# A change to a kernel

A Trainium2 kernel in raw Bass. Each change is traced through the code before it is run; then its result is given, and at the end why.

## The inputs

From the reference program:

~~~python
kernel_name = 'mk_adaln_d1_jaxref_r4_6d898b'
~~~

The reference program's inputs, by name, type and shape:

~~~text
L0_attn_x: float32 [2, 2048, 256]
L0_attn_qkv_w: float32 [768, 256]
L0_attn_qkv_b: float32 [768]
L0_attn_proj_w: float32 [256, 256]
L0_attn_proj_b: float32 [256]
L0_ffn_gate_w: float32 [8, 256]
L0_ffn_gate_b: float32 [8]
L0_ffn_expert_bias: float32 [8]
L0_ffn_w1: float32 [8, 256, 1024]
L0_ffn_b1: float32 [8, 1024]
L0_ffn_w2: float32 [8, 1024, 256]
L0_ffn_b2: float32 [8, 256]
L0_c: float32 [2, 256]
L0_wmod: float32 [256, 1536]
~~~

## The kernel

This version passes the check below. Parts that the changes do not touch are left out, as marked.

~~~python
from contextlib import ExitStack
import numpy as np
import concourse.bass as bass
from concourse import mybir
ALU = mybir.AluOpType
ACT = mybir.ActivationFunctionType
AX = mybir.AxisListType.X
F32 = mybir.dt.float32
F32R = mybir.dt.float32r
I32 = mybir.dt.int32
U32 = mybir.dt.uint32
P = 128
B, N, D = 2, 2048, 256
# ... lines 14 to 24 left out
CH = 512
CHUNKS = N // CH
STEPS = UNITS * CHUNKS
# ... lines 28 to 31 left out
AHEAD = 2
class Ctx:
    pass
def open_sem(ctx, nc, stage):
    return lambda name: ctx.enter_context(nc.semaphore(f"{stage}_{name}"))
def open_mem(ctx, nc, stage):
    sb = lambda name, shape, dt=F32: ctx.enter_context(nc.sbuf_tensor(f"{stage}_{name}", shape, dt))
    ps = lambda name, shape, dt=F32: ctx.enter_context(nc.psum_tensor(f"{stage}_{name}", shape, dt))
    return sb, ps
def setup(nc, g):
    with ExitStack() as ctx:
        sem = open_sem(ctx, nc, "set")
        sb, ps = open_mem(ctx, nc, "set")
# ... lines 45 to 50 left out
        psm = [ps(f"psm{b}", [P, 6 * D]) for b in range(B)]
# ... lines 52 to 73 left out
        def _(act):
            act.wait_ge(s_c, 16)
            nc.scalar.activation(cs[:, 0, :], cT[:].rearrange("p k b -> p (k b)"), ACT.Exp, scale=-1.0).then_inc(s_exp, 1)
# ... lines 77 to 144 left out
def qkv_stage(nc, g):
    with ExitStack() as ctx:
        sem = open_sem(ctx, nc, "qkv")
        sb, ps = open_mem(ctx, nc, "qkv")
# ... lines 149 to 159 left out
        hi = [sb(f"hi{i}", [P, 4, CH], F32R) for i in range(2)]
        lo = [sb(f"lo{i}", [P, 4, CH], F32R) for i in range(2)]
        pst = [ps(f"pst{i}", [P, KD, P]) for i in range(2)]
        psq = [ps(f"psq{i}", [P, 1024]) for i in range(2)]
        psr = [ps(f"psr{i}", [P, 4, P]) for i in range(2)]
# ... lines 165 to 170 left out
        def _(sp):
# ... lines 172 to 186 left out
            with sp.Fori(0, B) as b:
                with sp.Fori(0, 2) as half:
                    m = 2 * b + half
                    for c in range(2):
                        sp.wait_ge(s_lo, GROUP * m + 4 * c + 4 + AHEAD)
                        sp.sem_inc(s_tick_sp)
                        cols = bass.ds(half * 2 * CH + c * CH, CH)
# ... lines 194 to 256 left out
        def _(dve):
            dve.wait_ge(s_par, 48)
            dve.sem_inc(s_lo, AHEAD)
# ... lines 260 to 272 left out
                        if r >= 2:
                            dve.wait_ge(s_rw, t - 1)
                        nc.vector.tensor_add(qk[:, r % 2, :], psq[r % 2][:, 0:2 * D], qb[:, 0:2 * D]).then_inc(s_qb, 1)
                        v = g.V[:].rearrange("p (b h) t e -> p b h t e", b=B)
                        nc.vector.tensor_add(
                            v[:, bass.ds(b, 1), :, bass.ds(8 * half + r, 1), :].rearrange("p o h u e -> p (o h u) e"),
                            psq[r % 2][:, 2 * D:3 * D].rearrange("p (h e) -> p h e", h=PAIRS),
                            qb[:, 2 * D:3 * D].rearrange("p (h e) -> p h e", h=PAIRS)).then_inc(s_vb, 1)
                    def rotate(r):
                        t = GROUP * m + r
                        src = qk[:, r % 2, :].rearrange("p (h e) -> p h e", h=2 * H)
                        dve.wait_ge(s_qb, t + 1)
                        nc.vector.tensor_mul(rc[:, r % 2, :].rearrange("p (h e) -> p h e", h=2 * H), src,
                                             tab[:, 0, bass.ds(8 * half + r, 1), :].to_broadcast([P, 2 * H, HD])).then_inc(s_rc, 1)
                        dve.wait_ge(s_rc, t + 1)
                        dve.wait_ge(s_rw, t + 1)
                        if r >= 2:
                            dve.wait_ge(s_rt, t - 1)
                        nc.vector.tensor_add(rq[:, r % 2, :], rc[:, r % 2, :], rw[:, r % 2, :]).then_inc(s_rq, 1)
                    def low_part(r):
                        t = GROUP * m + r
                        c, o = r // 4, (r % 4) * P
                        dve.wait_ge(s_hi, t + 1)
                        if r % 4 == 0:
                            dve.wait_ge(s_put[c], 64 * m + 16)
                        for q, scale in ((0, SCALE), (1, 1.0)):
                            last = nc.vector.scalar_tensor_tensor(
                                lo[c][:, 2 * q:2 * q + 2, o:o + P], psr[r % 2][:, 2 * q:2 * q + 2, :], scale,
                                hi[c][:, 2 * q:2 * q + 2, o:o + P].bitcast(F32), ALU.mult, ALU.subtract)
                        last.then_inc(s_lo, 1)
                    for k in range(GROUP + 2):
                        if k < GROUP:
                            normalise(k)
                        if 1 <= k <= GROUP:
                            add_bias(k - 1)
                            rotate(k - 1)
                        if k >= 2:
                            low_part(k - 2)
        @block.tensor
        def _(pe):
            pe.wait_ge(s_par, 48)
            with pe.Fori(0, T // GROUP) as m:
                def tiles_in(r):
                    t = GROUP * m + r
                    pe.wait_ge(s_hm, 2 * t + 2)
                    if r >= 2:
                        pe.wait_ge(s_hT, t - 1)
                    for k in range(KD):
                        last = nc.tensor.transpose(pst[r % 2][:, k, :], hm[:, r % 2, k * P:(k + 1) * P], g.ident[:])
                    last.then_inc(s_tr, 1)
                def project(r):
                    t = GROUP * m + r
                    pe.wait_ge(s_hT, t + 1)
                    if r >= 2:
                        pe.wait_ge(s_vb, t - 1)
                    for n0, n1 in ((0, 512), (512, QKV)):
                        for k in range(KD):
                            last = nc.tensor.matmul(psq[r % 2][:, n0:n1], hT[:, r % 2, k, :], wq[:, k, n0:n1],
                                                    start=k == 0, stop=k == KD - 1)
                    last.then_inc(s_q, 1)
                def tiles_out(r):
                    t = GROUP * m + r
                    pe.wait_ge(s_rq, t + 1)
                    pe.wait_ge(s_lo, t - 1 + AHEAD if r >= 2 else t - r + AHEAD)
                    for k in range(4):
                        last = nc.tensor.transpose(psr[r % 2][:, k, :], rq[:, r % 2, k * P:(k + 1) * P], g.ident[:])
                    last.then_inc(s_rt, 1)
                for k in range(GROUP + 2):
                    if k < GROUP:
                        tiles_in(k)
                    if 1 <= k <= GROUP:
                        project(k - 1)
                    if k >= 2:
                        tiles_out(k - 2)
def attention(nc, g):
    KT = N // P
    GROUPS = KT // 2
    EARLY = 2
    SLOTS = 8
    BODY = GROUP
# ... lines 353 to 358 stand in the diff
        sb, ps = open_mem(ctx, nc, "att")
        K = [sb(f"K{i}", [P, N], F32R) for i in range(2)]
        QM = [sb(f"QM{i}", [P, 2, CH], F32R) for i in range(2)]
        QE = [sb(f"QE{i}", [P, 2, CH], F32R) for i in range(2)]
        VU = [sb(f"VU{i}", [P, KT, 2, VW]) for i in range(2)]
        probs = sb("probs", [P, SLOTS, 2 * CH])
        mx = sb("mx", [P, 8, 4])
        m8 = sb("m8", [P, 8])
        mh = sb("mh", [P, 8], F32R)
        mt = sb("mt", [P, 4, P])
# ... lines 369 to 376 stand in the diff
        queries_in = [sem(f"queries_in{i}") for i in range(2)]
        queries_moved = sem("queries_moved")
        buffers_set = sem("buffers_set")
        sel_set = sem("sel_set")
        values_in = sem("values_in")
        max_products = sem("max_products")
        maxima = sem("maxima")
        chain = sem("chain")
        shifts_ready = sem("shifts_ready")
        shifts_turned = sem("shifts_turned")
        shifts_placed = sem("shifts_placed")
        scores = sem("scores")
        exps = sem("exps")
        pv_groups = sem("pv_groups")
        sums_out = sem("sums_out")
        gathered = sem("gathered")
        recips = sem("recips")
# ... lines 394 to 399 stand in the diff
            with eng.Fori(0, ITERS - 1) as it:
                body(it, False)
            body(ITERS - 1, True)
        @block.sync
        def _(sp):
            def hold(semaphore, value):
                sp.wait_ge(semaphore, value)
                sp.sem_inc(tick_sp)
            def rows(part, which, first, cols):
                return g.qkT[part][which, bass.ds(first, HD), cols]
            def load_keys(i, unit):
                for hh in range(2):
                    for at, part in ((0, 0), (16, 1), (34, 0)):
                        sp.dma_start(K[i][64 * hh + at:64 * hh + at + HD, :].bitcast(F32),
                                     rows(part, 1, unit * 2 * HD + HD * hh, slice(0, N))).then_inc(keys_in[i], 16)
            def load_queries(i, unit, c):
                for hh in range(2):
                    for at, part in ((0, 0), (16, 0), (34, 1)):
                        sp.dma_start(QM[i][64 * hh + at:64 * hh + at + HD, hh, :].bitcast(F32),
                                     rows(part, 0, unit * 2 * HD + HD * hh, slice(c * CH, (c + 1) * CH))
                                     ).then_inc(queries_in[i], 16)
            def move_queries(i):
                sp.dma_start(QE[i][:].bitcast(F32), QM[i][:].bitcast(F32)).then_inc(queries_moved, 16)
            hold(buffers_set, 8)
            load_keys(0, 0)
            load_queries(0, 0, 0)
            load_queries(1, 0, 1)
            load_keys(1, 1)
            hold(queries_in[0], 96)
            move_queries(0)
            hold(queries_moved, 16)
            hold(max_products, 32)
            load_queries(0, 0, 2)
            def body(it, last):
                for r in range(BODY):
                    s = BODY * it + r
                    if r % CHUNKS == 1 and not (last or r < CHUNKS):
                        hold(pv_groups, steps_done(s - 1))
                        load_keys(0, 2 * it + 2)
                    if not (last and r == BODY - 1):
                        n = (r + 1) // 2
                        hold(queries_in[(r + 1) % 2], 96 * (4 * it + n + 1))
                        hold(pv_groups, steps_done(s))
                        move_queries((r + 1) % 2)
                    if not (last and r >= BODY - 3):
                        hold(max_products, 32 * (s + 2))
                        hold(queries_moved, 16 * (s + 2))
                        n = r + 3
                        load_queries((r + 1) % 2, 2 * it + n // CHUNKS, n % CHUNKS)
                if not last:
                    hold(pv_groups, steps_done(BODY * it + BODY))
                    load_keys(1, 2 * it + 3)
            over_iterations(sp, body)
        @block.gpsimd
        def _(pool):
            for i in range(2):
                nc.gpsimd.memset(K[i][:].bitcast(F32), 1.0).then_inc(buffers_set, 1)
                nc.gpsimd.memset(QM[i][:].bitcast(F32), 0.0).then_inc(buffers_set, 1)
                nc.gpsimd.memset(VU[i][:], 0.0).then_inc(buffers_set, 1)
            nc.gpsimd.memset(mt[:], 0.0).then_inc(buffers_set, 1)
            nc.gpsimd.memset(sel[:], 0.0).then_inc(buffers_set, 1)
            pool.wait_ge(buffers_set, 8)
            for i in range(2):
                nc.gpsimd.memset(VU[i][:, :, :, HD:WIDTH], 1.0).then_inc(sel_set, 1)
            for hh in range(2):
                for par in range(2):
                    nc.gpsimd.affine_select(out=sel[:, hh, :], in_=sel[:, hh, :], compare_op=ALU.not_equal, fill=1.0,
                                            base=-32 * (2 * hh + par), pattern=[[-1, WIDTH]],
                                            channel_multiplier=1).then_inc(sel_set, 1)
                    pool.wait_ge(sel_set, 3 + 2 * hh + par)
            def load_values(i, unit):
                nc.gpsimd.tensor_copy(VU[i][:, :, :, 0:HD],
                                      g.V[:, bass.ds(unit, 1), :, :].rearrange("p o t (h e) -> p (o t) h e", h=2)
                                      ).then_inc(values_in, 1)
            load_values(0, 0)
            load_values(1, 1)
            def body(it, last):
                if last:
                    return
                for i in range(2):
                    pool.wait_ge(pv_groups, steps_done(BODY * it + CHUNKS * (i + 1)))
                    pool.sem_inc(tick)
                    load_values(i, 2 * it + 2 + i)
# ... lines 483 to 508 stand in the diff
                for qt in range(4):
# ... lines 510 to 516 stand in the diff
                for hh in range(2):
                    for par in range(2):
                        kt, quad = 2 * j + par, 2 * hh + par
                        last = nc.tensor.matmul(PV[32 * quad:32 * quad + VW, :], VU[r // CHUNKS][:, kt, hh, :],
                                                probs[:, kt % SLOTS, hh * CH:(hh + 1) * CH],
                                                start=j == 0, stop=j == GROUPS - 1, tile_position=(0, 32 * quad))
                last.then_inc(pv_groups, 1)
            def gather(s):
                pe.wait_ge(outputs, s + 1)
                pe.wait_ge(sums_out, s + 2)
                for qt in range(4):
                    last = nc.tensor.matmul(MISC[:, qt * 2 * WIDTH:(qt + 1) * 2 * WIDTH], sums[:, qt * P:(qt + 1) * P],
                                            sel[:].rearrange("p h e -> p (h e)"), start=True, stop=True)
                last.then_inc(gathered, 1)
# ... lines 531 to 564 stand in the diff
                        if j == GROUPS - 2 and not final:
                            turn_shifts(s + 1)
                        value_products(s, r, it, j)
                if not final:
                    pe.wait_ge(shifts_placed, 2 * s + 4)
                gather(s)
            over_iterations(pe, body)
        @block.scalar
        def _(act):
            def place_shifts(s, r):
                act.wait_ge(queries_moved, 16 * (s + 1))
                act.wait_ge(shifts_turned, s + 1)
                for hh in range(2):
                    at = slice(64 * hh + 32, 64 * hh + 34)
                    nc.scalar.copy(QE[r % 2][at, hh, :], MISC[at, :]).then_inc(shifts_placed, 1)
            act.sem_inc(exps, AHEAD)
            act.sem_inc(sums_out, 1)
            place_shifts(0, 0)
            def body(it, last):
# ... lines 584 to 596 stand in the diff
            over_iterations(act, body)
# ... lines 598 to 609 stand in the diff
                dve.wait_ge(chain, 3 * s + 1)
                nc.vector.tensor_scalar_mul(mh[:], m8[:], -1.0).then_inc(chain, 1)
                if not (isinstance(s, int) and s == 0):
                    dve.wait_ge(shifts_turned, s)
                dve.wait_ge(chain, 3 * s + 2)
                cols = mt[:].rearrange("p q (h c) -> p q h c", h=2)
                m = m8[:].rearrange("p (q h) -> p q h", h=2)
                top = mh[:].bitcast(F32).rearrange("p (q h) -> p q h", h=2)
                nc.vector.tensor_copy(cols[:, :, :, 32], top).then_inc(chain, 1)
                nc.vector.scalar_tensor_tensor(cols[:, :, :, 33], m, -1.0, top, ALU.mult, ALU.subtract
                                               ).then_inc(shifts_ready, 1)
            def normalise(s, it, r):
                dve.wait_ge(gathered, s + 2)
                src = MISC[:, 0:8 * WIDTH].rearrange("p (q h e) -> p q h e", q=4, h=2)
                nc.vector.reciprocal(rden[:], src[:, :, :, HD]).then_inc(recips, 1)
                dve.wait_ge(recips, s + 1)
                u = 2 * it + r // CHUNKS
                t0 = 4 * (r % CHUNKS)
                for hh in range(2):
                    last = nc.vector.tensor_mul(
                        g.O[:, bass.ds(u, 1), t0:t0 + 4, hh * HD:(hh + 1) * HD].rearrange("p o t e -> p (o t) e"),
                        src[:, :, hh, 0:HD], rden[:, :, hh:hh + 1].to_broadcast([P, 4, HD]))
                last.then_inc(outputs, 1)
            dve.sem_inc(maxima, AHEAD)
            dve.sem_inc(outputs, 1)
            dve.wait_ge(buffers_set, 8)
            for grp in range(GROUPS):
                max_group(0, grp)
            shifts(0)
            for grp in range(EARLY):
                max_group(1, grp)
            def body(it, last):
                for r in range(BODY):
                    s = BODY * it + r
                    final = last and r == BODY - 1
                    for j in range(GROUPS):
                        if j < GROUPS - EARLY:
                            if not final:
                                max_group(s + 1, j + EARLY)
                                if j == GROUPS - EARLY - 1:
                                    shifts(s + 1)
                        elif not (last and r >= BODY - 2):
                            max_group(s + 2, j - GROUPS + EARLY)
                        if j == 3 and r > 0:
                            normalise(s - 1, it, r - 1)
                normalise(s, it, r)
            over_iterations(dve, body)
def projection(nc, g):
    with ExitStack() as ctx:
        sem = open_sem(ctx, nc, "proj")
        sb, ps = open_mem(ctx, nc, "proj")
        wp = sb("wp", [P, KD, D])
        pb = sb("pb", [P, D])
        oc = sb("oc", [P, 2, D])
        oT = sb("oT", [P, 2, KD, P])
        y = sb("y", [P, 2, D])
        yg = sb("yg", [P, 2, D])
        st = sb("st2", [P, T, 6])
        pst = [ps(f"pst{i}", [P, KD, P]) for i in range(2)]
        psy = [ps(f"psy{i}", [P, CH]) for i in range(2)]
        (s_par, s_oc, s_tr, s_oT, s_prod, s_y, s_yg, s_x, s_st, s_tick) = [
            sem(n) for n in "s_par s_oc s_tr s_oT s_prod s_y s_yg s_x s_st s_tick".split()]
        block = ctx.enter_context(nc.Block())
        @block.sync
        def _(sp):
            sp.dma_start(wp[:], g.wpT.rearrange("(k p) n -> p k n", p=P)).then_inc(s_par, 16)
            sp.dma_start(pb[:], g.proj_b.partition_broadcast(P)).then_inc(s_par, 16)
            sp.wait_ge(s_par, 32)
        @block.gpsimd
        def _(pool):
            with pool.Fori(0, B) as b:
                with pool.Fori(0, 2) as half:
                    m = 2 * b + half
                    def pick(r):
                        t = GROUP * m + r
                        if r >= 2:
                            pool.wait_ge(s_tr, t - 1)
                            pool.sem_inc(s_tick)
                        src = g.O[:].rearrange("p (b h) t e -> p b h t e", b=B)
                        nc.gpsimd.tensor_copy(
# ... lines 690 to 776 left out
def gate_stage(nc, g):
    with ExitStack() as ctx:
        sem = open_sem(ctx, nc, "gate")
        sb, ps = open_mem(ctx, nc, "gate")
# ... lines 781 to 786 left out
        pst = [ps(f"pst{i}", [P, KD, P]) for i in range(2)]
        psg = [ps(f"psg{i}", [P, CH]) for i in range(2)]
# ... lines 789 to 873 left out
def routing(nc, g):
    KS = B * N // FT
    with ExitStack() as ctx:
        sem = open_sem(ctx, nc, "route")
        sb, ps = open_mem(ctx, nc, "route")
# ... lines 879 to 895 left out
        psr = ps("psr", [P, CH])
        psc = ps("psc", [P, CH])
# ... lines 898 to 924 left out
        def _(dve):
# ... lines 926 to 933 left out
            then(nc.vector.reduce_max(best[:], g.logits[:], AX))
            then(nc.vector.tensor_tensor(eq[:], g.logits[:], over_e(best[:]), ALU.is_equal))
            then(nc.vector.tensor_tensor(eq[:], eq[:], over_t(rev), ALU.mult))
            then(nc.vector.reduce_max(best[:], eq[:], AX))
# ... lines 938 to 946 left out
            then(nc.vector.reduce_sum(tiles[:], more[:], AX))
# ... lines 948 to 954 left out
            then(nc.vector.reduce_sum(slotf[:], place[:], AX))
# ... lines 956 to 958 left out
            then(nc.vector.reduce_sum(which[:], past[:], AX))
            then(nc.vector.tensor_scalar_min(which[:], which[:], float(E - 1)))
            nc.vector.tensor_copy(g.which[:], which[:]).then_inc(s_v, 1)
def experts(nc, g):
    SUB = FT // P
    with ExitStack() as ctx:
        sem = open_sem(ctx, nc, "ffn")
        sb, ps = open_mem(ctx, nc, "ffn")
# ... lines 967 to 974 left out
        pst = [ps(f"pst{i}", [P, KD, FT]) for i in range(2)]
        psh = [ps(f"psh{i}", [P, 2, FT]) for i in range(4)]
        psy = [ps(f"psy{i}", [P, SUB, D]) for i in range(2)]
# ... lines 978 to 1012 left out
        def _(act):
            act.sem_inc(hid_ready, AHEAD * KF)
            def copy_turned(k, par, i):
                act.wait_ge(turned, k + 1 + AHEAD)
                nc.scalar.copy(hT[par][:], pst[par][:]).then_inc(hT_ready, 1)
            def store(k, par):
                act.wait_ge(y_ready, k + 1 + AHEAD)
# ... lines 1020 to 1039 left out
        def _(dve):
            dve.sem_inc(y_ready, AHEAD)
# ... lines 1042 to 1049 left out
        def _(pe):
            pe.sem_inc(turned, AHEAD)
# ... lines 1052 to 1060 left out
            def tile(k, par, i, last):
# ... lines 1062 to 1073 left out
                for s in range(SUB):
                    for f in range(KF):
                        if s == 0:
                            pe.wait_ge(hid_ready, KF * k + f + 1 + AHEAD * KF)
# ... lines 1078 to 1081 left out
def combine(nc, g):
    FLIGHT = 8
    with ExitStack() as ctx:
        sem = open_sem(ctx, nc, "comb")
        sb, ps = open_mem(ctx, nc, "comb")
# ... lines 1087 to 1204 left out
~~~

## The check

Each version is built for the chip and then run in the instruction-level simulator with its race detector on. The run must end, and the outputs must be finite and agree with the reference within bounds. A version can fail by a data race, a semaphore race, a deadlock, NaN or inf, wrong values, a read of memory that it has not written, or a refusal by the build. The simulator fills memory that was never written with NaN and refuses most reads of bytes that still belong to an earlier tile.

## Change 1, to the kernel above

~~~diff
--- before.py
+++ after.py
@@ -353,6 +353,8 @@
     ITERS = STEPS // BODY
     VW = 32
     WIDTH = HD + 1
+    BANKS = 3
+    EACH = 2 * KT
     USED = 64 + ROWS
     with ExitStack() as ctx:
         sem = open_sem(ctx, nc, "att")
@@ -369,8 +371,8 @@
         sums = sb("sums", [P, CH])
         sel = sb("sel", [P, 2, WIDTH])
         rden = sb("rden", [P, 4, 2])
-        PS = [ps(f"PS{i}", [P, 2 * CH]) for i in range(2)]
-        PM = [ps(f"PM{i}", [P, CH]) for i in range(2)]
+        PS = [ps(f"PS{i}", [P, CH]) for i in range(BANKS)]
+        PM = [ps(f"PM{i}", [P, CH]) for i in range(BANKS)]
         PV = ps("PV", [P, CH])
         MISC = ps("MISC", [P, CH])
         keys_in = [sem(f"keys_in{i}") for i in range(2)]
@@ -394,6 +396,8 @@
         outputs = sem("outputs")
         tick, tick_sp = sem("tick"), sem("tick_sp")
         block = ctx.enter_context(nc.Block())
+        def last_user(n, i):
+            return n - (BANKS if i >= BANKS - 1 else BANKS - 1) + 1
         def steps_done(n):
             return GROUPS * n + SLOTS // 2
         def over_iterations(eng, body):
@@ -483,26 +487,21 @@
             over_iterations(pool, body)
         @block.tensor
         def _(pe):
-            def score_products(s, r, kt):
-                pe.wait_ge(exps, KT * s + kt + 1)
-                for hh in range(2):
-                    last = nc.tensor.matmul(PS[kt % 2][:, hh * CH:(hh + 1) * CH],
-                                            K[r % BODY // CHUNKS][0:USED, kt * P:(kt + 1) * P], QE[r % 2][0:USED, hh, :],
-                                            start=True, stop=True)
-                last.then_inc(scores, 1)
-            def max_group(s, r, it, grp, h):
-                qt, i = grp // 2, (r % BODY) // CHUNKS
-                if grp == 0 and h == 0:
+            def score_product(s, r, i):
+                kt, hh = i // 2, i % 2
+                pe.wait_ge(exps, last_user(EACH * s + i, i) + AHEAD)
+                nc.tensor.matmul(PS[i % BANKS][:], K[r % BODY // CHUNKS][0:USED, kt * P:(kt + 1) * P],
+                                 QE[r % 2][0:USED, hh, :], start=True, stop=True).then_inc(scores, 1)
+            def max_product(s, r, it, i):
+                qt, kc, hh, u = i // 8, i // 2 % 4, i % 2, (r % BODY) // CHUNKS
+                if i == 0:
                     pe.wait_ge(queries_in[r % 2], 96 * (4 * it + r // 2 + 1))
                     if r % CHUNKS == 0:
-                        pe.wait_ge(keys_in[i], 96 * (it + r // BODY + 1))
-                kc = 2 * (grp % 2) + h
-                for hh in range(2):
-                    n = 32 * s + 8 * qt + 2 * kc + hh
-                    pe.wait_ge(maxima, n + 1)
-                    nc.tensor.matmul(PM[hh][:], QM[r % 2][0:USED, hh, qt * P:(qt + 1) * P],
-                                     K[i][0:USED, kc * CH:(kc + 1) * CH], start=True, stop=True
-                                     ).then_inc(max_products, 1)
+                        pe.wait_ge(keys_in[u], 96 * (it + r // BODY + 1))
+                pe.wait_ge(maxima, last_user(EACH * s + i, i) + AHEAD)
+                nc.tensor.matmul(PM[i % BANKS][:], QM[r % 2][0:USED, hh, qt * P:(qt + 1) * P],
+                                 K[u][0:USED, kc * CH:(kc + 1) * CH], start=True, stop=True
+                                 ).then_inc(max_products, 1)
             def turn_shifts(s):
                 pe.wait_ge(shifts_ready, s + 1)
                 pe.wait_ge(outputs, s if not isinstance(s, int) else max(s, 1))
@@ -510,7 +509,7 @@
                     last = nc.tensor.transpose(MISC[:, qt * P:(qt + 1) * P], mt[:, qt, :], g.ident[:])
                 last.then_inc(shifts_turned, 1)
             def value_products(s, r, it, j):
-                pe.wait_ge(exps, KT * s + 2 * j + 2 + AHEAD)
+                pe.wait_ge(exps, EACH * s + 4 * j + 4 + AHEAD)
                 if j == 0:
                     pe.wait_ge(sums_out, s + 1)
                     pe.wait_ge(values_in, 2 * it + r // CHUNKS + 1)
@@ -531,34 +530,31 @@
             pe.sem_inc(pv_groups, SLOTS // 2)
             pe.sem_inc(gathered, 1)
             pe.wait_ge(sel_set, 6)
-            for grp in range(2 * GROUPS):
-                max_group(0, 0, 0, grp // 2, grp % 2)
+            for i in range(EACH):
+                max_product(0, 0, 0, i)
             turn_shifts(0)
-            for grp in range(2 * EARLY):
-                max_group(1, 1, 0, grp // 2, grp % 2)
+            for i in range(4 * EARLY):
+                max_product(1, 1, 0, i)
             pe.wait_ge(shifts_placed, 2)
-            for kt in range(2):
-                score_products(0, 0, kt)
+            for i in range(4):
+                score_product(0, 0, i)
             def body(it, last):
                 for r in range(BODY):
                     s = BODY * it + r
                     final = last and r == BODY - 1
                     for j in range(GROUPS):
-                        def maxima_half(h):
+                        if j == GROUPS - 1 and not final:
+                            pe.wait_ge(shifts_placed, 2 * s + 4)
+                        for h in range(4):
                             if j < GROUPS - EARLY:
                                 if not final:
-                                    max_group(s + 1, r + 1, it, j + EARLY, h)
+                                    max_product(s + 1, r + 1, it, 4 * (j + EARLY) + h)
                             elif not (last and r >= BODY - 2):
-                                max_group(s + 2, r + 2, it, j - GROUPS + EARLY, h)
-                        maxima_half(0)
-                        if j == GROUPS - 1 and not final:
-                            pe.wait_ge(shifts_placed, 2 * s + 4)
-                        for h in range(2):
+                                max_product(s + 2, r + 2, it, 4 * (j - GROUPS + EARLY) + h)
                             if j < GROUPS - 1:
-                                score_products(s, r, 2 * j + 2 + h)
+                                score_product(s, r, 4 * (j + 1) + h)
                             elif not final:
-                                score_products(s + 1, r + 1, h)
-                        maxima_half(1)
+                                score_product(s + 1, r + 1, h)
                         if j == 2 and r > 0:
                             pe.wait_ge(shifts_placed, 2 * s + 2)
                             gather(s - 1)
@@ -584,13 +580,15 @@
                 for r in range(BODY):
                     s = BODY * it + r
                     for kt in range(KT):
-                        n = KT * s + kt
                         if kt == KT - 2 and not (last and r == BODY - 1):
                             place_shifts(s + 1, r + 1)
                         if kt % 2 == 0:
                             act.wait_ge(pv_groups, (KT // 2) * s + kt // 2 + 1)
-                        act.wait_ge(scores, n + 1)
-                        nc.scalar.activation(probs[:, kt % SLOTS, :], PS[kt % 2][:], ACT.Exp).then_inc(exps, 1)
+                        for hh in range(2):
+                            i = 2 * kt + hh
+                            act.wait_ge(scores, EACH * s + i + 1)
+                            nc.scalar.activation(probs[:, kt % SLOTS, hh * CH:(hh + 1) * CH], PS[i % BANKS][:], ACT.Exp
+                                                 ).then_inc(exps, 1)
                     act.wait_ge(pv_groups, steps_done(s + 1))
                     act.wait_ge(gathered, s + 1)
                     nc.scalar.copy(sums[:], PV[:]).then_inc(sums_out, 1)
@@ -598,12 +596,10 @@
         @block.vector
         def _(dve):
             def max_group(s, grp):
-                qt = grp // 2
-                for kc in range(2 * (grp % 2), 2 * (grp % 2) + 2):
-                    for hh in range(2):
-                        n = 32 * s + 8 * qt + 2 * kc + hh
-                        dve.wait_ge(max_products, n + 1)
-                        nc.vector.reduce_max(mx[:, 2 * qt + hh, kc:kc + 1], PM[hh][:], AX).then_inc(maxima, 1)
+                for i in range(4 * grp, 4 * grp + 4):
+                    qt, kc, hh = i // 8, i // 2 % 4, i % 2
+                    dve.wait_ge(max_products, EACH * s + i + 1)
+                    nc.vector.reduce_max(mx[:, 2 * qt + hh, kc:kc + 1], PM[i % BANKS][:], AX).then_inc(maxima, 1)
             def shifts(s):
                 dve.wait_ge(maxima, 32 * s + 32 + AHEAD)
                 nc.vector.reduce_max(m8[:], mx[:], AX).then_inc(chain, 1)
~~~

### Trace

1. The diff, hunk by hunk.
 - Constants `BANKS = 3` and `EACH = 2 * KT`. KT = 2048/128 = 16, so EACH = 32.
 - `PS` goes from two [P, 1024] tensors to three [P, 512]; `PM` goes from two [P, 512] to three.
 - New helper `last_user(n, i)`.
 - PE: `score_products` (a key tile, both heads) becomes `score_product` (one head). `max_group` becomes `max_product`. Banks are `i % BANKS`, and the waits on `exps` and `maxima` change.
 - PE `value_products`: the `exps` threshold counts halves.
 - PE prologue and body: loops over single products, and the `shifts_placed` wait at the last j moves before the first max product.
 - ACT: two activations per tile, one `exps` increment each.
 - DVE `max_group`: the same 32 reductions, from `PM[i % BANKS]`.

2. PSUM space. Each [P, 512] fp32 tensor is 2 KiB per partition, one bank. PS 3 + PM 3 + PV 1 + MISC 1 = 8 banks, and the Trainium skill's PSUM page gives 8 per partition. Before it was 4 + 2 + 1 + 1 = 8. Each product writes 512 columns into one bank, so its shape is legal, and the activation of [P, 512] into `probs[:, kt % SLOTS, hh * CH:(hh + 1) * CH]` matches. Space closes.

3. Does `last_user` name the right earlier use, given that 32 is not a multiple of 3? Within a step, the bank of i was last used by i-3, so n-2 uses must be finished, and the helper gives n - 3 + 1 = n-2. At a step's start:
 - i = 0 takes bank 0, last used by 30 of the step before (30 % 3 = 0), which is n-2. The helper gives n-1 finished uses, which covers it.
 - i = 1 takes bank 1, last used by 31, again n-2. Covered.
 - i = 2 takes bank 2, last used by 29, which is n-5. The helper takes the branch with 3 and asks for n-2, more than needed and safe.
 With both counters seeded by AHEAD = 2, s = 0 gives thresholds 1, 2, 2, 3 for i = 0..3. The overwrite suspicion closes for both PS and PM.

4. Do the consumers' counts agree? ACT waits `scores >= 32s + i + 1` before reading `PS[i % BANKS]`, and PE increments once per product in the same order. `value_products(s, j)` waits `EACH * s + 4 * j + 4 + AHEAD`, which is the exps of tiles 2j and 2j+1, both heads. For j = 0: 4 + 2 = 6. DVE waits `max_products >= 32s + i + 1`, and `qt, kc, hh` decode i as the old n = 8qt + 2kc + hh did, on both engines. `shifts` still waits 32s + 32 + 2. `hold(max_products, 32 * (s + 2))` still counts 32 per step. These agree.

5. `probs` slots: ACT waits at even kt for `pv_groups >= 8s + kt/2 + 1`, with 4 seeded. At kt = 8 that is 8s + 5, so group 0 of step s is finished before slot 0 is rewritten. Both halves follow the same wait. Closes.

6. Prologue. `for i in range(4): score_product(0, 0, i)`. i = 3 wants exps >= 3, one real exp. ACT has done `place_shifts(0, 0)` (PE had issued `turn_shifts(0)`), then at kt = 0 it wants pv_groups >= 1 (4 seeded) and scores >= 1. It runs exp 0, exps becomes 3, and PE goes on. No stall here.

7. A middle trip, j = 3 of step 0. PE issues score_product(0, 16..19). For i = 19 it wants 17 + 2, which is exp 16, the first half of tile 8. ACT at kt = 8 wants pv_groups >= 5, which is group 0; PE issued `value_products` for j = 0 long before. Progress is possible. For j = 6, score 31 wants exp 28, tile 14. ACT at kt = 14 first does `place_shifts(s + 1, r + 1)`, which waits `shifts_turned >= s + 2`. Is that turn issued by then? `turn_shifts(s + 1)` stands after the h loop of j = 6, whereas score 31 stands inside that loop. So already here PE, at i = 31, threshold 29 + 2 = 31 with s = 0, needs exp 28, the first half of tile 14, and ACT does not start tile 14 before `place_shifts(1, 1)`, whose `shifts_turned >= 2` comes from PE's later `turn_shifts(1)`.

8. Check of that count. At j = 6, `score_product(s, r, 4 * (j + 1) + h)` with h = 3 gives i = 31. `last_user(31, 31)` = 31 - 3 + 1 = 29, plus AHEAD 2 = 31. Seeds give 2, so 29 real exps are needed, indices 0 to 28. Index 28 is kt = 14, hh = 0. ACT's code at `kt == KT - 2`, which is 14, calls `place_shifts` before the `for hh` loop. It therefore holds at 28 real exps (0 to 27), counter 30. PE holds at 31. PE's stream is in order, so `turn_shifts(1)` behind the wait is not reached. The two wait on each other for ever.

9. Did the old code have this knot? There, tile 15 (j = 6, h = 1) waited exps >= 15 + 1 = 16, 14 real exps, tiles 0 to 13, all before `place_shifts`. Four score banks held tiles 14 and 15 unread; three banks hold only three halves.

10. The same shortage appears at j = 7: `score_product(s + 1, r + 1, 3)` wants 32(s+1) + 1 real exps, the first of the next step. ACT before it waits `pv_groups >= steps_done(s + 1)` = 8(s+1) + 4, which needs `value_products(s, r, it, 7)`, issued after that score. It is a second cycle, met later.

11. Could another engine supply the missing increments? `exps` is raised only by ACT's seed and activations, and `shifts_turned` only by `turn_shifts`. DVE is not the obstacle: PE issues the step 1 max products by j = 5, so `shifts(1)` can complete; only PE's place in its stream withholds the transpose.

12. The bank and count arithmetic holds and no earlier race was found. The first failure is expected in step 0 at j = 6, on every schedule: PE waits for exp 28 while ACT waits for the shifts that PE turns afterwards. The forecast is a deadlock.

Verdict before the run: it deadlocks (chance of passing: 2 in 100).

### Result

The version deadlocked.

~~~text
DeadlockException: Deadlock detected!
simulate(): machine quiescent with 10 timeline(s) still parked — deadlock:
  Core 0: PE waits for ACT, ACT waits for PE.
  The program has branches, so an instruction said to be still to come may never run.
  Core 0: PE is stuck at I-2278 (Matmult, kernel.py:493): att_exps (Sem146) is 30 and must be >= 31. ACT I-5594 (Activation, kernel.py:590) adds 1 on each pass of its loop, and ACT is stuck in that loop at I-5727; 511 more instructions would add to it.
  Core 0: ACT is stuck at I-5727 (TensorCopy, kernel.py:575): att_shifts_turned (Sem143) is 1 and must be >= 2. PE I-2284 (Matmult, kernel.py:509) would add 1, but comes 5 instructions after I-2278, where PE is stuck; 14 more instructions would add to it.
  Core 0: DVE is stuck at I-7794 (TensorReduce, kernel.py:602): att_max_products (Sem139) is 68 and must be >= 69. PE I-2011 (Matmult, kernel.py:502) adds 1 on each pass of its loop, and PE is stuck in that loop at I-2278; 471 more instructions would add to it.
  Core 0: SP is stuck at I-1431 (EventSemaphore, just before kernel.py:426): att_pv_grou
~~~

## Trying a fix

Steps 7, 8 and 10 found it: PE holds `att_exps` at 30 of 31, ACT holds `att_shifts_turned` at 1 of 2. The fourth score of each group must follow that group's `turn_shifts` and `value_products`; deferring it there cures both cycles.

~~~diff
--- before.py
+++ after.py
@@ -552,7 +552,7 @@
                             elif not (last and r >= BODY - 2):
                                 max_product(s + 2, r + 2, it, 4 * (j - GROUPS + EARLY) + h)
-                            if j < GROUPS - 1:
+                            if h < BANKS and j < GROUPS - 1:
                                 score_product(s, r, 4 * (j + 1) + h)
-                            elif not final:
+                            elif h < BANKS and not final:
                                 score_product(s + 1, r + 1, h)
                         if j == 2 and r > 0:
@@ -562,4 +562,8 @@
                             turn_shifts(s + 1)
                         value_products(s, r, it, j)
+                        if j < GROUPS - 1:
+                            score_product(s, r, 4 * (j + 1) + BANKS)
+                        elif not final:
+                            score_product(s + 1, r + 1, BANKS)
                 if not final:
                     pe.wait_ge(shifts_placed, 2 * s + 4)
~~~

Score 31 now follows `turn_shifts(s + 1)`, and score 3 of the next step follows the group that ACT's copy into `sums` awaits. Scores keep their order, so banks and counts stand. The three scores left inside the loop need only exps of groups already scored, as does `value_products`. PSUM stays at 8 banks. `K` and `QE` reloads never touch the deferred score's buffer. A pass is likely; the remaining risk is a hidden fault in later steps that the early stop never reached. Chance of passing: 89 in 100.

The patched version passed the check.

The patched version passed, so the patch cures both cycles and keeps the three-bank rings; it was not run on a chip. It gives up issuing the fourth score ahead of `value_products`, for j = 0 to 5 too.

- "of each group must": with ACT's `place_shifts` at `kt == KT - 2`, only j = 6 and j = 7 need it, j = 6 to come after `turn_shifts(s + 1)` and j = 7 to come after `value_products`.
- "never touch": both buffers are rewritten later. For the score of step s + 1 issued at j = 7, `move_queries` rewrites its `QE` buffer for step s + 3, but after `hold` on `steps_done(s + 2)`. `load_keys` rewrites a `K` buffer only after a `hold` on `pv_groups` that covers the four steps that read it.

Neither hunk was run alone.

## Why change 1 failed

The rule comes from the code: a wait must not need, directly or through the in-order streams of other engines, an increment that its own engine issues only behind that wait. In the passing kernel, tile 15 asked for exps >= 16, 14 real ones, all before `place_shifts`, and the next step's first two tiles asked for no exp of that step.

A chip would hang too: the Trainium skill's page on debugging hangs lists an unsatisfiable set of waits as a cause.

The trace in hindsight. Steps 7 and 8 decided it. Step 11's claim that DVE is not the obstacle agrees with `max_products` at 68: 64 products of steps 0 and 1 plus four of step 2 at j = 6. Step 9's recount holds: 15 + 1 - 2 = 14 real exps. The cycle in step 10 is not reached in the failing run; its arithmetic holds, and the patched version lacks it because `score_product(s + 1, r + 1, BANKS)` now follows the last value group. The deciding steps rested on printed lines. The pass also supports steps 2 to 5: the repair leaves the bank layout, `last_user`, the counts and the `probs` waits as they were, and the check found no race, wrong value or refusal by the build.

To carry over. When a ring of PSUM banks is regrouped so that the producer may run fewer units ahead, recount at each point where the consumer waits for something the producer issues later, here `place_shifts` and `steps_done(s + 1)`, whether the producer can still reach that instruction.
